# A change to a kernel

A Trainium2 kernel in raw Bass. Each change is traced through the code before it is run; then its result is given, and at the end why.

## The inputs

From the reference program:

~~~python
kernel_name = 'mk_vit_tower_d2_tok_img768_r4_bea04e'
~~~

The reference program's inputs, by name, type and shape:

~~~text
x: float32 [32, 96, 96, 3]
L0_tok_gamma: float32 [3840]
L0_tok_beta: float32 [3840]
L0_tok_W: float32 [3840, 192]
L0_tok_b: float32 [192]
L0_attn_Wq: float32 [192, 192]
L0_attn_bq: float32 [192]
L0_attn_Wk: float32 [192, 192]
L0_attn_bk: float32 [192]
L0_attn_Wv: float32 [192, 192]
L0_attn_bv: float32 [192]
L0_ffn_gate_w: float32 [16, 192]
L0_ffn_shared_wg: float32 [2, 192, 768]
L0_ffn_shared_wu: float32 [2, 192, 768]
L0_ffn_shared_wd: float32 [2, 768, 192]
L0_ffn_wg: float32 [16, 192, 768]
L0_ffn_wu: float32 [16, 192, 768]
L0_ffn_wd: float32 [16, 768, 192]
L1_attn_w_q: float32 [192, 768]
L1_attn_w_k: float32 [192, 768]
L1_attn_w_v: float32 [192, 768]
L1_attn_w_o: float32 [768, 192]
L1_attn_b_o: float32 [192]
L1_ffn_router_w: float32 [8, 192]
L1_ffn_Wg: float32 [8, 768, 192]
L1_ffn_Wu: float32 [8, 768, 192]
L1_ffn_Wd: float32 [8, 192, 768]
~~~

## The kernel

This version passes the check below. Parts that the changes do not touch are left out, as marked.

~~~python
import numpy as np
import concourse.bass as bass
from concourse import mybir
from concourse.alu_op_type import AluOpType as ALU
ACT = mybir.ActivationFunctionType
AX = mybir.AxisListType
F32 = mybir.dt.float32
BF16 = mybir.dt.bfloat16
F16 = mybir.dt.float16
U32 = mybir.dt.uint32
BATCH, IMG, CH, PATCH, D = 32, 96, 3, 16, 192
SIDE = IMG // PATCH
# ... lines 13 to 16 left out
G = PER * SEQ
NT = -(-BATCH // PER)
PAD_TOKENS = NT * G
LAST = TOKENS - (NT - 1) * G
KD = 96
TAP_CHUNKS = 8
HEADS = 12
HD = (16, 64)
INNER = (HEADS * HD[0], HEADS * HD[1])
HIDDEN = 768
HC = HIDDEN // 128
EXPERTS = (16, 8)
BT = 96
BLOCK = 2 * BT
# ... lines 31 to 33 left out
MASKED = -(2.0 ** 100)
X_SCALE, W_SCALE = 16.0, 64.0
XW = 1 / (X_SCALE * W_SCALE)
QKV_SCALE = 16.0
P_SCALE = 4096.0
def tap_table():
# ... lines 40 to 46 left out
    rows, counts = [], []
    for n, taps in sorted(classes.items()):
        taps = taps + [None] * (-len(taps) % TAP_CHUNKS)
        for i in range(0, len(taps), TAP_CHUNKS):
            rows.append(taps[i:i + TAP_CHUNKS])
            counts.append(n)
    return rows, counts
TAPS, TAP_COUNTS = tap_table()
TP = len(TAPS)
C_IDENT = 0
# ... lines 57 to 60 left out
C_THRESH = C_IOTA_B + max(BLOCKS)
N_THRESH = -(-TOKENS // BLOCK)
C_PIDX = C_THRESH + N_THRESH
# ... lines 64 to 70 stand in the diff
    c[:, C_IDENT:C_IDENT + 128] = np.eye(128)
    c[:, C_UPPER:C_UPPER + G] = p[:, None] < np.arange(G)[None, :]
    c[:, C_ONES:C_ONES + 128] = 1
    c[:, C_IOTA_E:C_IOTA_E + max(EXPERTS)] = np.arange(max(EXPERTS))
    c[:, C_IOTA_B:C_IOTA_B + max(BLOCKS)] = np.arange(max(BLOCKS))
    c[:, C_THRESH:C_THRESH + N_THRESH] = BLOCK * np.arange(N_THRESH)
    c[:, C_PIDX] = p
    c[LAST:, C_INVALID + NT - 1] = 100
# ... lines 79 to 85 stand in the diff
    def sb(name, shape, dt=F32):
        return nc.alloc_sbuf_tensor(name, shape, dt)
    def sem(name):
# ... lines 89 to 91 left out
    ps = nc.alloc_psum_tensor("ps", [128, 8, 512], F32)
    cst = sb("cst", [128, C_ALL])
    h = sb("h", [G, NT, D])
# ... lines 95 to 101 stand in the diff
    rstd = sb("rstd", [G, NT])
    var = sb("var", [G, NT])
    rinv = sb("rinv", [G, NT])
    ident = cst[:, C_IDENT:C_IDENT + 128]
    ones = cst[:, C_ONES:C_ONES + 128]
    big = sb("big", [128, TAP_CHUNKS * 5 * D])
    w5_sb = big[:TP, :].rearrange("p (c g n) -> p c g n", c=TAP_CHUNKS, g=5)
# ... lines 109 to 121 left out
    ah, al = sb("ah", [128, 2, W_COLS[1]], F16), sb("al", [128, 2, W_COLS[1]], F16)
# ... lines 123 to 127 left out
    qkh = work[:, 0:o_qkl].bitcast(F16).rearrange("p (q n) -> p q n", q=4)
    qkl = work[:, o_qkl:o_prob].bitcast(F16).rearrange("p (q n) -> p q n", q=4)
    prob = work[:G, o_prob:o_pth].rearrange("p (n t) -> p n t", n=HEADS)
    pth = work[:G, o_pth:o_ptl].bitcast(F16).rearrange("p (n t) -> p n t", n=HEADS)
    ptl = work[:G, o_ptl:o_ctx].bitcast(F16).rearrange("p (n t) -> p n t", n=HEADS)
# ... lines 133 to 138 stand in the diff
    rs = sb("rs", [G, HEADS])
    graw = [sb(f"graw{l}", [KD, 2, EXPERTS[l]]) for l in range(2)]
    gh = [sb(f"gh{l}", [KD, 2, EXPERTS[l]], F16) for l in range(2)]
    gl = [sb(f"gl{l}", [KD, 2, EXPERTS[l]], F16) for l in range(2)]
    wraw = sb("wraw", [KD, 4, HIDDEN])
    half = 4 * HIDDEN // 2
    wah = [shared[:KD, s * half:(s + 1) * half].bitcast(F16).rearrange("p (q n) -> p q n", q=4) for s in range(2)]
    wal = [shared[:KD, (2 + s) * half:(3 + s) * half].bitcast(F16).rearrange("p (q n) -> p q n", q=4)
# ... lines 147 to 172 left out
    xgh, xgl = sb("xgh", [KD, 2, 2, BLOCK], F16), sb("xgl", [KD, 2, 2, BLOCK], F16)
# ... lines 174 to 176 left out
    hsh = big[:, 0:HC * 4 * G].rearrange("p (m t) -> p m t", m=HC)
    yg = big[:G, 0:2 * NT * D].rearrange("p (k t n) -> p k t n", k=2, t=NT)
# ... lines 179 to 185 left out
    s_const_set, s_zfill, s_setup, s_weff = sem("s_const_set"), sem("s_zfill"), sem("s_setup"), sem("s_weff")
    s_const_ps, s_crow, s_crep, s_cs = sem("s_const_ps"), sem("s_crow"), sem("s_crep"), sem("s_cs")
# ... lines 188 to 193 left out
    A = [{n: sem(f"a{l}_{n}") for n in a_names + (("ctp", "cte", "op") if l else ())} for l in range(2)]
    m_names = ("lgp", "oh", "cnt", "ex", "exr", "idx", "scat", "comb", "ydone")
    M = [{n: sem(f"m{l}_{n}") for n in m_names + (() if l else ("gup", "silu", "mul", "dnp", "dne"))}
         for l in range(2)]
    b_names = ("tp", "teh", "te", "wh", "wl", "gu", "sl", "hm", "dn", "ye")
    B = [{n: sem(f"b{l}_{n}") for n in b_names} for l in range(2)]
    w_in = [sems(f"b{l}_w", 4) for l in range(2)]
    xg_in, wd_in, y_out, g_y = ([sems(f"b{l}_{n}", 2) for l in range(2)] for n in ("xg", "wd", "yo", "gy"))
# ... lines 202 to 224 left out
    def wait_from(eng, s, value):
        if not isinstance(value, int) or value > 0:
            eng.wait_ge(s, value)
# ... lines 228 to 231 left out
    with block:
        @block.sync
        def _(sp):
# ... lines 235 to 238 left out
            sp.dma_start(cst[:, :], const).then_inc(s_const, 16)
# ... lines 240 to 259 left out
            for l in range(2):
# ... lines 261 to 276 left out
                def step(n, s, k, more):
# ... lines 278 to 281 left out
                    if isinstance(n, int) and n == 0:
# ... lines 283 to 286 left out
                    if not isinstance(n, int) or n >= 1:
                        load_down(n - 1, 1 - s)
                    if not isinstance(n, int) or n >= 3:
                        store_y(n - 3, 1 - s)
                over_blocks(pairs, step)(sp)
# ... lines 292 to 297 left out
            for t in range(NT):
                rows = G if t < NT - 1 else LAST
                sp.wait_ge(M[1]["comb"], t + 1)
                sp.dma_start(out[t * G:t * G + rows, :], h[:rows, t, :]).then_inc(s_out, 16)
            sp.wait_ge(s_out, 16 * NT)
        @block.gpsimd
        def _(pool):
            constants = [(zero[:, :], 0.0), (xh[KD:, :, :], 0.0), (xh[KD:KD + 1, 1, :], X_SCALE), (xl[KD:, :, :], 0.0)]
            for l in range(2):
                constants += [(vh[l][:, :, HD[l]:], QKV_SCALE), (vl[l][:, :, HD[l]:], 0.0)]
            for n, (to, value) in enumerate(constants):
                nc.gpsimd.memset(to, value).then_inc(s_const_set, 1)
                pool.wait_ge(s_const_set, n + 1)
            pool.wait_ge(t_in[1], 16)
            pool.dma_start(araw[0], a0_w).then_inc(s_attw[0], 16)
            for l, src in ((0, gate0), (1, gate1)):
# ... lines 314 to 319 stand in the diff
                    pool.wait_ge(t_in[n % 2], 16 * (n // 2 + 1))
                pool.dma_start(slots_dram[lo:lo + 768, :].rearrange("(p r) n -> p (r n)", r=6), zero[:, :]
                               ).then_inc(s_zfill, 16)
            splits = 0
            def split(high, low, raw, done):
                nonlocal splits
                splits += 1
                nc.gpsimd.tensor_scalar(raw, raw, W_SCALE, None, ALU.mult).then_inc(s_high, 1)
                pool.wait_ge(s_high, 2 * splits - 1)
                nc.gpsimd.tensor_copy(high, raw).then_inc(s_high, 1)
                pool.wait_ge(s_high, 2 * splits)
                nc.gpsimd.tensor_tensor(low, raw, high, ALU.subtract).then_inc(done, 1)
# ... lines 332 to 346 left out
            for l in range(2):
# ... lines 348 to 351 left out
                for t in range(NT):
                    rows = G if t < NT - 1 else LAST
                    for k in range(2):
                        nc.gpsimd.indirect_dma_start(
                            out=slots_dram, out_offset=bass.IndirectOffsetOnAxis(ap=slot_i[:rows, k, t:t + 1], axis=0),
                            in_=xn[:rows, t, :], in_offset=None).then_inc(m["scat"], 16)
# ... lines 358 to 360 left out
                for t in range(NT):
                    for k in range(2):
                        if t:
                            pool.wait_ge(g_y[l][k], 16 * t)
                        nc.gpsimd.indirect_dma_start(
# ... lines 366 to 371 stand in the diff
            n = 0
            for c in range(TAP_CHUNKS):
                if c % 2 == 0:
                    pe.wait_ge(s_w5[c // 2], 16)
                for g in range(5):
                    mm = nc.tensor.matmul(ps[:1, 5, 0:D], b5_sb[:, c, g:g + 1], w5_sb[:, c, g, :],
                                          start=n == 0, stop=n == 5 * TAP_CHUNKS - 1)
                    n += 1
            mm.then_inc(s_const_ps, 1)
            pe.wait_ge(s_const, 16)
            pe.wait_ge(s_weff, 1)
            def tile(t, s, k):
                pe.wait_ge(t_in[s], 16 * (k + 1))
                pe.wait_ge(t_h[s], k)
                for c in range(TAP_CHUNKS):
                    nc.tensor.matmul(ps[:G, s, 0:D + 1], xc[:, s, c, :], weff[:, c, :],
                                     start=c == 0, stop=c == TAP_CHUNKS - 1)
                pe.wait_ge(t_red[s], k + 1)
                nc.tensor.matmul(ps[:G, s, D + 1:D + 2], xss[:, s, :], cst[:TP, C_COUNT:C_COUNT + 1],
                                 start=True, stop=True).then_inc(t_mm[s], 1)
# ... lines 392 to 399 left out
            def product(out, left, right, start, stop):
                for n, (a, b) in enumerate(((0, 0), (0, 1), (1, 0))):
                    mm = nc.tensor.matmul(out, left[a], right[b], start=start and n == 0, stop=stop and n == 2)
                return mm
            def turn(i):
                for t in range(NT):
# ... lines 406 to 408 left out
                    for c in range(2):
                        mm = nc.tensor.transpose(ps[:KD, t % 4, c * G:(c + 1) * G],
                                                 xn[:, t, c * KD:(c + 1) * KD], ident[:G, :G])
                    mm.then_inc(n_tp, 1)
# ... lines 413 to 422 stand in the diff
                    else:
                        pe.wait_ge(a["qkl"], sets * g + q - 1)
                    for j in range(3):
                        n = 3 * q + j
                        for c in range(2):
                            mm = product(ps[:, 4 + q % 2, j * G:(j + 1) * G],
                                         [w[:, c, n * 128:(n + 1) * 128] for w in (ah, al)],
                                         [x[:, c, bass.ds(g * G, G)] for x in (xh, xl)], c == 0, c == 1)
                    mm.then_inc(a["qkp"], 1)
                def project_v(g):
                    pe.wait_ge(a["qkl"], sets * (g + 1))
                    w, o = INNER[l] // (l + 1), 2 * 384 * (l + 1)
                    for b in range(l + 1):
                        for c in range(2):
                            mm = product(ps[:G, 4 + b, 0:w], [x[:, c, bass.ds(g * G, G)] for x in (xh, xl)],
# ... lines 438 to 482 stand in the diff
                    if not isinstance(g, int) or g < NT - 1:
                        pe.wait_ge(a["ve"], g + 2)
                    for j in range(6):
                        mm = nc.tensor.transpose(ps[:, 4 + j // 3, (j % 3) * G:(j % 3 + 1) * G],
                                                 ctx[:, j * 128:(j + 1) * 128], ident[:G, :G])
                        if j % 3 == 2:
                            mm.then_inc(a["ctp"], 1)
                def project_out(g):
                    for j in range(6):
                        if j == 0:
                            pe.wait_ge(a["cte"], 2 * g + 2)
# ... lines 494 to 501 stand in the diff
                    if more:
                        for q in range(2):
                            if before:
                                pe.wait_ge(a["cte"], 2 * g - 1 + q)
# ... lines 506 to 521 stand in the diff
                body(0, True, True)
                with pe.Fori(1, NT - 1) as g:
                    body(g, True)
                body(NT - 1, False)
# ... lines 526 to 529 left out
            def experts(l):
                m, b = M[l], B[l]
                E = EXPERTS[l]
                pe.wait_ge(s_gate_split, 2)
                for t in range(NT):
                    for c in range(2):
                        mm = product(ps[:G, 0, t * E:(t + 1) * E],
                                     [x[:KD, c, t * G:(t + 1) * G] for x in (xh, xl)],
                                     (gh[l][:, c, :], gl[l][:, c, :]), c == 0, c == 1)
                mm.then_inc(m["lgp"], 1)
                pe.wait_ge(m["oh"], 1)
                nc.tensor.matmul(ps[:G, 4, 0:NT * E], cst[:G, C_UPPER:C_UPPER + G],
# ... lines 542 to 546 left out
                if l == 0:
# ... lines 548 to 550 left out
                    def down(e, gi):
                        nonlocal ny
                        pe.wait_ge(m["mul"], HC * (3 * e + gi + 1))
                        for j, t in enumerate(GROUPS[gi]):
                            if ny >= 4:
                                pe.wait_ge(m["dne"], ny - 3)
                            for q in range(HC):
                                mm = nc.tensor.matmul(ps[:G, 4 + ny % 4, 0:D], hsh[:, q, j * G:(j + 1) * G],
                                                      wd[:, e, q, :], start=q == 0, stop=q == HC - 1)
                            mm.then_inc(m["dnp"], 1)
                            ny += 1
                    for e in range(2):
                        for gi, tiles in enumerate(GROUPS):
                            lo, w = tiles[0] * G, len(tiles) * G
                            pe.wait_ge(s_shared_split, 4 * (e + 1))
                            for q in range(HC):
                                if n >= 2:
                                    pe.wait_ge(m["mul"], n - 1)
                                for u in range(2):
                                    for c in range(2):
                                        mm = product(ps[:, 2 * (n % 2) + u, 0:w],
                                                     [m_[:, 2 * c + u, q * 128:(q + 1) * 128] for m_ in (wah[e], wal[e])],
                                                     [x[:KD, c, lo:lo + w] for x in (xh, xl)], c == 0, c == 1)
                                mm.then_inc(m["gup"], 1)
# ... lines 575 to 577 left out
                def turn_x(n, s, k):
                    pe.wait_ge(xg_in[l][s], 16 * (k + 1))
                    wait_from(pe, b["te"], n - 1)
                    for c in range(2):
                        for j in range(2):
                            mm = nc.tensor.transpose(ps[:KD, 4 + s, c * BLOCK + j * BT:c * BLOCK + (j + 1) * BT],
                                                     xg[:, s, j, c * KD:(c + 1) * KD], ident[:BT, :BT])
                    mm.then_inc(b["tp"], 1)
                def gate_up(n, s, k):
                    pe.wait_ge(b["wl"], 4 * (n + 1))
                    pe.wait_ge(b["te"], n + 1)
                    for third in range(3):
                        pair = (s + third) % 2
                        wait_from(pe, b["hm"], 3 * n + third - 1)
                        for u in range(2):
                            for i in range(2):
                                q = 2 * third + i
                                for c in range(2):
                                    mm = product(ps[:, 2 * pair + u, i * BLOCK:(i + 1) * BLOCK],
                                                 [w[:, 2 * c + u, q * 128:(q + 1) * 128] for w in (wah[s], wal[s])],
                                                 (xgh[:, s, c, :], xgl[:, s, c, :]), c == 0, c == 1)
                        mm.then_inc(b["gu"], 1)
                def down_y(n, s, k):
# ... lines 601 to 603 left out
                    for j in range(2):
                        for q in range(HC):
                            mm = nc.tensor.matmul(ps[:BT, 6 + s, j * D:(j + 1) * D], hb[:, s, q, j * BT:(j + 1) * BT],
                                                  wd[:, s, q, :], start=q == 0, stop=q == HC - 1)
                    mm.then_inc(b["dn"], 1)
                def step(n, s, k, more):
# ... lines 610 to 624 left out
        def _(act):
# ... lines 626 to 646 left out
            def evacuate_turned(i):
                for t in range(NT):
                    act.wait_ge(n_tp, NT * i + t + 1)
                    nc.scalar.mul(xh[:KD, :, t * G:(t + 1) * G],
                                  ps[:KD, t % 4, 0:2 * G].rearrange("p (c t) -> p c t", c=2), X_SCALE
                                  ).then_inc(n_xh, 1)
            def split_piece(l, n, s, p, used):
                act.wait_ge(w_in[l][p], 16 * (n + 1))
                used()
# ... lines 656 to 666 stand in the diff
                    w = HEADS // (l + 1)
                    for b in range(l + 1):
                        op = nc.scalar.mul(vh[l][:, b * w:(b + 1) * w, 0:HD[l]],
                                           ps[:G, 4 + b, 0:w * HD[l]].rearrange("p (h d) -> p h d", h=w),
                                           XW * QKV_SCALE)
                    op.then_inc(a["vh"], 1)
                def take_context(g):
                    for i in range(2):
# ... lines 675 to 706 stand in the diff
                body(0, True, True)
                with act.Fori(1, NT - 1) as g:
                    body(g, True)
# ... lines 710 to 712 left out
            def experts(l):
                m, b = M[l], B[l]
                E = EXPERTS[l]
# ... lines 716 to 718 left out
                if l == 0:
                    n = 0
                    for e in range(2):
                        for tiles in GROUPS:
                            w = len(tiles) * G
                            for q in range(HC):
                                act.wait_ge(m["gup"], n + 1)
                                if n >= 2:
                                    act.wait_ge(m["mul"], n - 1)
                                nc.scalar.activation(silu[:, n % 2, 0:w], ps[:, 2 * (n % 2), 0:w], ACT.Silu,
                                                     scale=XW
# ... lines 730 to 733 left out
                def free(n):
                    if isinstance(n, int) and n < 2:
# ... lines 736 to 739 left out
                def take_x(n, s):
                    act.wait_ge(b["tp"], n + 1)
                    free(n)
                    nc.scalar.mul(xgh[:, s, :, :].rearrange("p c t -> p (c t)"), ps[:KD, 4 + s, 0:2 * BLOCK], X_SCALE
# ... lines 744 to 755 left out
                def step(n, s, k, more):
# ... lines 757 to 763 left out
                    if not isinstance(n, int) or n >= 1:
# ... lines 765 to 768 left out
                over_blocks(pairs, step)(act)
# ... lines 770 to 778 left out
        def _(dve):
            count = [0]
            def link(op, before=None):
                op.then_inc(dve_own, 1)
                if before is None:
                    count[0] += 1
                    dve.wait_ge(dve_own, count[0])
                else:
                    dve.wait_ge(dve_own, before + 1)
            dve.wait_ge(s_gamma, 16)
            for c in range(0, TAP_CHUNKS, 2):
                dve.wait_ge(s_w5[c // 2], 16)
                dve.wait_ge(s_fold, c + 2)
                for g in range(1, 5):
                    for cc in (c, c + 1):
                        op = nc.vector.scalar_tensor_tensor(out=weff[:, cc, 0:D], in0=w5_sb[:, cc, g, :],
                                                            scalar=g5_sb[:, cc, g:g + 1], in1=weff[:, cc, 0:D],
                                                            op0=ALU.mult, op1=ALU.add)
                    link(op)
            dve.wait_ge(s_const, 16)
            nc.vector.tensor_copy(weff[:, :, D:D + 1],
# ... lines 800 to 806 stand in the diff
            def tile(t, s, k):
                dve.wait_ge(t_sq[s], k + 1)
                dve.wait_ge(t_mm[s], k)
                nc.vector.tensor_reduce(xss[:, s, :], xsq[:, s, :, :].rearrange("p c t -> p t c"), AX.X, ALU.add
                                        ).then_inc(t_red[s], 1)
            alternating(dve, 0, NT, tile)
            def inverse_root(n):
                link(nc.vector.reciprocal(rinv[:, :], var[:, :]))
                dve.sem_inc(s_var, 1)
                dve.wait_ge(s_root, n)
                link(nc.vector.tensor_tensor(rinv[:, :], rstd[:, :], rstd[:, :], ALU.mult))
                link(nc.vector.tensor_tensor(rinv[:, :], rinv[:, :], var[:, :], ALU.mult))
                link(nc.vector.tensor_scalar(rinv[:, :], rinv[:, :], -0.5, 1.5, ALU.mult, ALU.add))
                link(nc.vector.tensor_tensor(rstd[:, :], rstd[:, :], rinv[:, :], ALU.mult))
# ... lines 821 to 825 left out
            link(nc.vector.tensor_scalar(tst[:, :, :], tst[:, :, :], 1.0 / FEATURES, None, ALU.mult))
            link(nc.vector.tensor_tensor(var[:, :], tst[:, :, 0], tst[:, :, 0], ALU.mult))
            link(nc.vector.tensor_tensor(var[:, :], tst[:, :, 1], var[:, :], ALU.subtract))
            link(nc.vector.tensor_scalar(var[:, :], var[:, :], TOK_EPS, None, ALU.add))
            inverse_root(1)
            link(nc.vector.scalar_tensor_tensor(out=shift[:, :], in0=tst[:, :, 0], scalar=-1.0, in1=rstd[:, :],
                                                op0=ALU.mult, op1=ALU.mult))
            for t in range(NT):
                op = nc.vector.scalar_tensor_tensor(out=h[:, t, :], in0=h[:, t, :], scalar=rstd[:, t:t + 1],
                                                    in1=cs_sb[:, 1, :], op0=ALU.mult, op1=ALU.add)
            link(op)
            for t in range(NT):
                op = nc.vector.scalar_tensor_tensor(out=h[:, t, :], in0=cs_sb[:, 0, :], scalar=shift[:, t:t + 1],
                                                    in1=h[:, t, :], op0=ALU.mult, op1=ALU.add)
            link(op)
            def split_piece(l, n, s, p):
                dve.wait_ge(B[l]["wh"], 4 * n + p + 1)
                nc.vector.scalar_tensor_tensor(out=wal[s][:, p, :], in0=wraw[:, p, :], scalar=W_SCALE,
                                               in1=wah[s][:, p, :], op0=ALU.mult, op1=ALU.subtract
                                               ).then_inc(B[l]["wl"], 1)
            def normalise(i):
# ... lines 847 to 854 left out
                for t in range(NT):
                    nc.vector.tensor_scalar(xn[:, t, :], h[:, t, :], mv[:, t, 0:1], rstd[:, t:t + 1],
                                            ALU.subtract, ALU.mult).then_inc(n_xn, 1)
                for t in range(NT):
                    dve.wait_ge(n_xh, NT * i + t + 1)
                    nc.vector.scalar_tensor_tensor(
                        out=xl[:KD, :, t * G:(t + 1) * G],
                        in0=ps[:KD, t % 4, 0:2 * G].rearrange("p (c t) -> p c t", c=2), scalar=X_SCALE,
                        in1=xh[:KD, :, t * G:(t + 1) * G], op0=ALU.mult, op1=ALU.subtract).then_inc(n_xt, 1)
                if i == 2:
                    dve.wait_ge(s_wo, 32)
                    link(nc.vector.tensor_tensor(h[:, :, :], h[:, :, :],
                                                 bo[:, :].unsqueeze(1).to_broadcast([G, NT, D]), ALU.add))
# ... lines 868 to 879 stand in the diff
                    for b in range(l + 1):
                        op = nc.vector.scalar_tensor_tensor(
                            out=vl[l][:, b * w:(b + 1) * w, 0:hd],
                            in0=ps[:G, 4 + b, 0:w * hd].rearrange("p (h d) -> p h d", h=w),
# ... lines 884 to 890 stand in the diff
                def take_out(g):
                    dve.wait_ge(a["op"], g + 1)
# ... lines 893 to 925 stand in the diff
                                            ).then_inc(a["ctx"], 1)
                    if l == 0:
                        dve.wait_ge(a["ctx"], g + 1)
                        nc.vector.tensor_tensor(row(g), row(g), ctx[:, 0:D], ALU.add).then_inc(a["out"], 1)
                    if more:
                        take_v(g + 1)
                for q in range(sets):
                    take_qk(0, q)
# ... lines 934 to 940 left out
                count[0] = first_own + own_n * NT
                dve.wait_ge(a["out"], NT)
            def route(l):
                m, E, NB = M[l], EXPERTS[l], BLOCKS[l]
                iota_e = cst[:, C_IOTA_E:C_IOTA_E + E]
                dve.wait_ge(m["lgp"], 1)
                link(nc.vector.tensor_scalar(lg[:, :, 0:E], ps[:G, 0, 0:NT * E].rearrange("p (t e) -> p t e", e=E),
                                             XW, None, ALU.mult))
# ... lines 949 to 951 left out
                nc.vector.tensor_tensor(tmp[:, 0, :, 0:E], lg[:, :, 0:E],
                                        m8[:, :, 0:1].to_broadcast([G, NT, E]), ALU.subtract)
                nc.vector.tensor_tensor(pw[:, 1, :], m8[:, :, 1], m8[:, :, 0], ALU.subtract).then_inc(m["ex"], 1)
# ... lines 955 to 957 left out
                for k in range(2):
                    op = nc.vector.tensor_tensor(idxf[:, k, :], i8[:, :, k], cst[:G, C_INVALID:C_INVALID + NT], ALU.add)
                link(op)
                for k in range(2):
                    op = nc.vector.tensor_tensor(oh[:, k, :, 0:E], iota_e[:G, :].unsqueeze(1).to_broadcast([G, NT, E]),
                                                 idxf[:, k, :].unsqueeze(2).to_broadcast([G, NT, E]), ALU.is_equal)
# ... lines 964 to 1014 left out
            def experts(l):
                m, b = M[l], B[l]
                route(l)
                if l == 0:
                    n = ny = 0
                    for e in range(2):
                        for gi, tiles in enumerate(GROUPS):
                            w = len(tiles) * G
                            for q in range(HC):
# ... lines 1024 to 1027 left out
                                nc.vector.scalar_tensor_tensor(out=hsh[:, q, 0:w], in0=ps[:, 2 * (n % 2) + 1, 0:w],
                                                               scalar=XW, in1=silu[:, n % 2, 0:w], op0=ALU.mult,
                                                               op1=ALU.mult).then_inc(m["mul"], 1)
# ... lines 1031 to 1042 left out
                def take_x(n, s):
                    dve.wait_ge(b["teh"], n + 1)
                    nc.vector.scalar_tensor_tensor(out=xgl[:, s, :, :].rearrange("p c t -> p (c t)"),
                                                   in0=ps[:KD, 4 + s, 0:2 * BLOCK], scalar=X_SCALE,
                                                   in1=xgh[:, s, :, :].rearrange("p c t -> p (c t)"),
                                                   op0=ALU.mult, op1=ALU.subtract).then_inc(b["te"], 1)
                def multiply(n, s, third):
# ... lines 1050 to 1052 left out
                    nc.vector.scalar_tensor_tensor(
                        out=hb[:, s, 2 * third:2 * third + 2, :].rearrange("p q t -> p (q t)"),
                        in0=ps[:, 2 * pair + 1, 0:2 * BLOCK], scalar=XW, in1=silu[:, pair, 0:2 * BLOCK],
                        op0=ALU.mult, op1=ALU.mult).then_inc(b["hm"], 1)
                def step(n, s, k, more):
# ... lines 1058 to 1068 left out
                for t in range(NT):
                    for k in range(2):
# ... lines 1071 to 1075 left out
                        else:
                            op.then_inc(m["comb"], 1)
                dve.wait_ge(m["comb"], NT)
# ... lines 1079 to 1083 left out
def kernel(**inputs):
# ... lines 1085 to 1089 left out
    def parts(w):
# ... lines 1091 to 1094 left out
    for p, row in enumerate(TAPS):
# ... lines 1096 to 1108 left out
    for p, row in enumerate(TAPS):
# ... lines 1110 to 1153 left out
~~~

## The check

Each version is built for the chip and then run in the instruction-level simulator with its race detector on. The run must end, and the outputs must be finite and agree with the reference within bounds. A version can fail by a data race, a semaphore race, a deadlock, NaN or inf, wrong values, a read of memory that it has not written, or a refusal by the build. The simulator fills memory that was never written with NaN and refuses most reads of bytes that still belong to an earlier tile.

## Change 1, to the kernel above

~~~diff
--- before.py
+++ after.py
@@ -64,7 +64,7 @@
 C_INVALID = C_PIDX + 1
 C_COUNT = C_INVALID + NT
 C_MASK = C_COUNT + 1
-C_ALL = C_MASK + 3 * G
+C_ALL = C_MASK + 4 * G
 def shape_constants():
     c = np.zeros((128, C_ALL), np.float32)
     p = np.arange(128)
@@ -79,7 +79,7 @@
     c[:TP, C_COUNT] = TAP_COUNTS
     image = np.arange(G) // SEQ
     other = image[:, None] != image[None, :]
-    c[:G, C_MASK:] = np.tile(np.where(other, MASKED, 0.0), (1, 3))
+    c[:G, C_MASK:] = np.tile(np.where(other, MASKED, 0.0), (1, 4))
     return c
 def program(nc, const, xcol, w5, gamma5, beta5, tok_b, a0_w, a1_w, a1_wo, a1_bo, gate0, gate1,
             sh_wa, sh_wd, e0_wa, e0_wd, e1_wa, e1_wd, slots_dram, out):
@@ -95,7 +95,7 @@
     xn = sb("xn", [G, NT, D])
     xh, xl = sb("xh", [128, 2, PAD_TOKENS], F16), sb("xl", [128, 2, PAD_TOKENS], F16)
     identb = sb("identb", [G, G], BF16)
-    maskb = sb("maskb", [G, 3 * G], BF16)
+    maskb = sb("maskb", [G, 4 * G], BF16)
     zero = sb("zero", [128, 6 * D])
     st6 = sb("st6", [G, NT, 6])
     mv = sb("mv", [G, NT, 2])
@@ -133,6 +133,8 @@
     ctx = work[:G, o_ctx:o_ctxT]
     ctxT = work[:, o_ctxT:o_ctxT + 6 * G].rearrange("p (j t) -> p j t", j=6)
     araw = [work[:, 0:2 * w].rearrange("p (c n) -> p c n", c=2) for w in W_COLS]
+    kdh, kdl = ([big[:, p * 6 * G:(p + 1) * 6 * G].bitcast(F16).rearrange("p (c h t) -> p c h t", c=3 * (l + 1), t=G)
+                 for l in range(2)] for p in range(2))
     vh = [sb(f"vh{l}", [G, HEADS, HD[l] + 1], F16) for l in range(2)]
     vl = [sb(f"vl{l}", [G, HEADS, HD[l] + 1], F16) for l in range(2)]
     mx = sb("mx", [G, HEADS])
@@ -314,6 +316,9 @@
                 pool.dma_start(graw[l][:, :, :], src).then_inc(s_gatew, 16)
             pool.dma_start(wo[:, :, :], a1_wo).then_inc(s_wo, 16)
             pool.dma_start(bo[:, :], a1_bo).then_inc(s_wo, 16)
+            pool.wait_ge(s_weff, 1)
+            pool.wait_ge(s_const_ps, 1)
+            nc.gpsimd.memset(big[:, 0:12 * G], 0.0).then_inc(s_const_set, 1)
             for lo in range(0, SLOTS, 6 * 128):
                 n = lo // 768 + 2
                 if n < NT:
@@ -366,6 +371,9 @@
                             out=yg[:, k, t, :], out_offset=None, in_=slots_dram,
                             in_offset=bass.IndirectOffsetOnAxis(ap=slot_i[:, k, t:t + 1], axis=0)
                             ).then_inc(g_y[l][k], 16)
+                if l == 0:
+                    pool.wait_ge(m["comb"], NT)
+                    nc.gpsimd.memset(big[:, 0:12 * G], 0.0).then_inc(s_const_set, 1)
         @block.tensor
         def _(pe):
             pe.wait_ge(s_beta, 16)
@@ -413,10 +421,9 @@
                 pe.wait_ge(n_xt, NT * (i + 1))
             def attention(l):
                 a, hd, sets = A[l], HD[l], 2 * (l + 1)
-                per = 4 // (l + 1)
                 pe.wait_ge(s_att_split, l + 1)
                 pe.wait_ge(s_setup, 1)
-                pe.wait_ge(s_const_set, 8)
+                pe.wait_ge(s_const_set, 9 + l)
                 def project_qk(g, q):
                     if q < 2:
                         wait_from(pe, a["ve"], g)
@@ -438,45 +445,38 @@
                                          [m[:, c, o + b * w:o + (b + 1) * w] for m in (ah, al)],
                                          c == 0, c == 1)
                     mm.then_inc(a["vp"], 1)
-                def scores(g, half):
-                    if half == 0:
+                def scores(g, i):
+                    if i == 0:
                         pe.wait_ge(a["qkl"], sets * (g + 1))
-                    wait_from(pe, a["ptl"], 2 * g - 1 + half if not isinstance(g, int) or g else 0)
-                    for b in (2 * half, 2 * half + 1):
-                        nc.tensor.matmul(ps[:G, b, 0:3 * G], identb[:, :], maskb[:, :], start=True, stop=False,
-                                         skip_group_check=True)
-                    for pos in range(3):
-                        for b in (2 * half, 2 * half + 1):
-                            head = 4 * pos + b
-                            chunk, r = head // per, (head % per) * (128 // per)
-                            qs, js = chunk // 3, chunk % 3
-                            for i, (x, y) in enumerate(((qkh, qkh), (qkh, qkl), (qkl, qkh))):
-                                mm = nc.tensor.matmul(ps[:G, b, pos * G:(pos + 1) * G],
-                                                      x[r:r + hd, qs, js * G:(js + 1) * G],
-                                                      y[r:r + hd, sets // 2 + qs, js * G:(js + 1) * G],
-                                                      start=False, stop=pos == 2 and i == 2,
-                                                      skip_group_check=True)
+                    wait_from(pe, a["ptl"], 3 * g - 2 + i if not isinstance(g, int) or g else 0)
+                    nc.tensor.matmul(ps[:G, i, 0:4 * G], identb[:, :], maskb[:, :], start=True, stop=False,
+                                     skip_group_check=True)
+                    for c in range(l + 1):
+                        chunk = (l + 1) * i + c
+                        qs, js, w = chunk // 3, chunk % 3, 4 * G // (l + 1)
+                        for n, (x, y) in enumerate(((qkh, kdh), (qkh, kdl), (qkl, kdh))):
+                            mm = nc.tensor.matmul(ps[:G, i, c * w:(c + 1) * w], x[:, qs, js * G:(js + 1) * G],
+                                                  y[l][:, chunk, :, :].rearrange("p h t -> p (h t)"),
+                                                  start=False, stop=n == 2 and c == l, skip_group_check=True)
                     mm.then_inc(a["score"], 1)
-                def turn_probs(g, half):
-                    pe.wait_ge(a["exp"], 2 * g + 1 + half)
-                    for n in range(6 * half, 6 * half + 6):
-                        b, pos = n // 3, n % 3
-                        mm = nc.tensor.transpose(ps[:G, b, pos * G:(pos + 1) * G], prob[:, n, :], ident[:G, :G])
+                def turn_probs(g, i):
+                    pe.wait_ge(a["exp"], 3 * g + 1 + i)
+                    for j in range(4):
+                        mm = nc.tensor.transpose(ps[:G, i, j * G:(j + 1) * G], prob[:, 4 * i + j, :], ident[:G, :G])
                     mm.then_inc(a["ptp"], 1)
-                def mix(g, half):
-                    pe.wait_ge(a["ptl"], 2 * g + 1 + half)
-                    if half == 0:
+                def mix(g, i):
+                    pe.wait_ge(a["ptl"], 3 * g + 1 + i)
+                    if i == 0:
                         pe.wait_ge(a["ve"], g + 1)
                         wait_from(pe, a["ctx"], g)
                         if l == 1:
                             wait_from(pe, a["out"], g)
                     per_bank = HEADS // (l + 1)
-                    for n in range(6 * half, 6 * half + 6):
-                        head = 4 * (n % 3) + n // 3
+                    for head in range(4 * i, 4 * i + 4):
                         o = (head % per_bank) * (hd + 1)
-                        mm = product(ps[:G, 6 + head // per_bank, o:o + hd + 1], (pth[:, n, :], ptl[:, n, :]),
+                        mm = product(ps[:G, 6 + head // per_bank, o:o + hd + 1], (pth[:, head, :], ptl[:, head, :]),
                                      (vh[l][:, head, :], vl[l][:, head, :]), True, True)
-                    if half:
+                    if i == 2:
                         mm.then_inc(a["pv"], 1)
                 def turn_context(g):
                     pe.wait_ge(a["ctx"], g + 1)
@@ -494,8 +494,8 @@
                         mm = nc.tensor.matmul(ps[:G, 6, 0:D], ctxT[:, j, :], wo[:, j, :], start=j == 0, stop=j == 5)
                     mm.then_inc(a["op"], 1)
                 def body(g, more, first=False):
-                    scores(g, 0)
-                    scores(g, 1)
+                    for i in range(3):
+                        scores(g, i)
                     before = l == 1 and not first
                     if before:
                         turn_context(g - 1)
@@ -506,16 +506,15 @@
                             project_qk(g + 1, q)
                     if before:
                         project_out(g - 1)
-                    turn_probs(g, 0)
-                    if more and l == 1:
-                        project_qk(g + 1, 2)
-                    turn_probs(g, 1)
-                    if more and l == 1:
-                        project_qk(g + 1, 3)
+                    for i in range(3):
+                        turn_probs(g, i)
+                        if more and l == 1 and i < 2:
+                            project_qk(g + 1, 2 + i)
                     mix(g, 0)
                     if more:
                         project_v(g + 1)
                     mix(g, 1)
+                    mix(g, 2)
                 for q in range(sets):
                     project_qk(0, q)
                 project_v(0)
@@ -656,11 +655,21 @@
                 nc.scalar.mul(wah[s][:, p, :], wraw[:, p, :], W_SCALE).then_inc(B[l]["wh"], 1)
             def attention(l):
                 a, sets = A[l], 2 * (l + 1)
+                def head_rows(k, q):
+                    step, c = 32 * (l + 1), 3 * (q - l - 1)
+                    return [(slice(step * j, step * j + step), k[step * j:step * j + step, c:c + 3, j, :])
+                            for j in range(128 // step)]
                 def take_qk(g, q):
                     if q == 0:
-                        wait_from(act, a["score"], 2 * g)
+                        wait_from(act, a["score"], 3 * g)
                     act.wait_ge(a["qkp"], sets * g + q + 1)
-                    nc.scalar.mul(qkh[:, q, :], ps[:, 4 + q % 2, 0:3 * G], XW * QKV_SCALE).then_inc(a["qkh"], 1)
+                    if q > l:
+                        for rows, to in head_rows(kdh[l], q):
+                            op = nc.scalar.mul(to, ps[rows, 4 + q % 2, 0:3 * G].rearrange("p (c t) -> p c t", c=3),
+                                               XW * QKV_SCALE)
+                    else:
+                        op = nc.scalar.mul(qkh[:, q, :], ps[:, 4 + q % 2, 0:3 * G], XW * QKV_SCALE)
+                    op.then_inc(a["qkh"], 1)
                 def take_v(g):
                     act.wait_ge(a["vp"], g + 1)
                     wait_from(act, a["pv"], g)
@@ -675,32 +684,32 @@
                         act.wait_ge(a["ctp"], 2 * g + 1 + i)
                         nc.scalar.copy(ctxT[:, 3 * i:3 * i + 3, :].rearrange("p j t -> p (j t)"),
                                        ps[:, 4 + i, 0:3 * G]).then_inc(a["cte"], 1)
-                def exponentials(g, half):
-                    act.wait_ge(a["sub"], 2 * g + 1 + half)
-                    part = prob[:, 6 * half:6 * half + 6, :]
+                def exponentials(g, i):
+                    act.wait_ge(a["sub"], 3 * g + 1 + i)
+                    part = prob[:, 4 * i:4 * i + 4, :]
                     nc.scalar.activation(part, part, ACT.Exp, scale=float(HD[l]) ** -0.5 / QKV_SCALE ** 2
                                          ).then_inc(a["exp"], 1)
                 def take_probs(g, i):
                     if i == 0:
                         wait_from(act, a["pv"], g)
-                    act.wait_ge(a["ptp"], 2 * g + 1 + i)
-                    nc.scalar.mul(pth[:, 6 * i:6 * i + 6, :].rearrange("p (b j) t -> p b (j t)", b=2),
-                                  ps[:G, 2 * i:2 * i + 2, 0:3 * G], P_SCALE).then_inc(a["pth"], 1)
+                    act.wait_ge(a["ptp"], 3 * g + 1 + i)
+                    nc.scalar.mul(pth[:, 4 * i:4 * i + 4, :].rearrange("p j t -> p (j t)"),
+                                  ps[:G, i, 0:4 * G], P_SCALE).then_inc(a["pth"], 1)
                 def body(g, more, first=False):
                     if l == 1 and not first:
                         take_context(g - 1)
-                    for half in range(2):
-                        exponentials(g, half)
-                        if more:
-                            take_qk(g + 1, half)
-                    for half in range(2):
-                        take_probs(g, half)
-                        if more and l == 1:
-                            take_qk(g + 1, 2 + half)
+                    for i in range(3):
+                        exponentials(g, i)
+                        if more and i < 2:
+                            take_qk(g + 1, i)
+                    for i in range(3):
+                        take_probs(g, i)
+                        if more and l == 1 and i < 2:
+                            take_qk(g + 1, 2 + i)
                     if more:
                         take_v(g + 1)
                 act.wait_ge(s_setup, 1)
-                act.wait_ge(s_const_set, 8)
+                act.wait_ge(s_const_set, 9 + l)
                 for q in range(sets):
                     take_qk(0, q)
                 take_v(0)
@@ -800,7 +809,7 @@
                                   cst[:TP, C_COUNT:C_COUNT + 1].unsqueeze(2).to_broadcast([TP, TAP_CHUNKS, 1])
                                   ).then_inc(s_weff, 1)
             nc.vector.tensor_copy(identb[:, :], cst[:G, C_IDENT:C_IDENT + G])
-            nc.vector.tensor_copy(maskb[:, :], cst[:G, C_MASK:C_MASK + 3 * G]).then_inc(s_setup, 1)
+            nc.vector.tensor_copy(maskb[:, :], cst[:G, C_MASK:C_MASK + 4 * G]).then_inc(s_setup, 1)
             dve.wait_ge(s_const_ps, 1)
             dve.wait_ge(s_tokb, 16)
             nc.vector.tensor_tensor(crow[:, :], ps[:1, 5, 0:D], tokb_sb[:, :], ALU.add).then_inc(s_crow, 1)
@@ -868,12 +877,23 @@
             def attention(l):
                 a, hd, sets = A[l], HD[l], 2 * (l + 1)
                 dve.wait_ge(s_setup, 1)
-                dve.wait_ge(s_const_set, 8)
+                dve.wait_ge(s_const_set, 9 + l)
+                def head_rows(k, q):
+                    step, c = 32 * (l + 1), 3 * (q - l - 1)
+                    return [(slice(step * j, step * j + step), k[step * j:step * j + step, c:c + 3, j, :])
+                            for j in range(128 // step)]
                 def take_qk(g, q):
                     dve.wait_ge(a["qkh"], sets * g + q + 1)
-                    nc.vector.scalar_tensor_tensor(out=qkl[:, q, :], in0=ps[:, 4 + q % 2, 0:3 * G],
-                                                   scalar=XW * QKV_SCALE, in1=qkh[:, q, :], op0=ALU.mult,
-                                                   op1=ALU.subtract).then_inc(a["qkl"], 1)
+                    if q > l:
+                        for (rows, to), (_, high) in zip(head_rows(kdl[l], q), head_rows(kdh[l], q)):
+                            op = nc.vector.scalar_tensor_tensor(
+                                out=to, in0=ps[rows, 4 + q % 2, 0:3 * G].rearrange("p (c t) -> p c t", c=3),
+                                scalar=XW * QKV_SCALE, in1=high, op0=ALU.mult, op1=ALU.subtract)
+                    else:
+                        op = nc.vector.scalar_tensor_tensor(out=qkl[:, q, :], in0=ps[:, 4 + q % 2, 0:3 * G],
+                                                            scalar=XW * QKV_SCALE, in1=qkh[:, q, :], op0=ALU.mult,
+                                                            op1=ALU.subtract)
+                    op.then_inc(a["qkl"], 1)
                 def take_v(g):
                     dve.wait_ge(a["vh"], g + 1)
                     w = HEADS // (l + 1)
@@ -884,7 +904,7 @@
                             scalar=XW * QKV_SCALE, in1=vh[l][:, b * w:(b + 1) * w, 0:hd], op0=ALU.mult,
                             op1=ALU.subtract)
                     op.then_inc(a["ve"], 1)
-                own_n = 3
+                own_n = 4
                 first_own = count[0]
                 def row(g):
                     return h[:, bass.ds(g, 1), :].rearrange("p a n -> p (a n)")
@@ -893,33 +913,32 @@
                     nc.vector.tensor_tensor(row(g), ps[:G, 6, 0:D], row(g), ALU.add).then_inc(a["out"], 1)
                 def body(g, more, first=False):
                     own = first_own + own_n * g
-                    for half in range(2):
-                        banks = slice(2 * half, 2 * half + 2)
-                        scores = ps[:G, banks, 0:3 * G].rearrange("p b (j t) -> p b j t", j=3)
-                        maxima = mx[:, 6 * half:6 * half + 6].rearrange("p (b j) -> p b j", b=2)
-                        dve.wait_ge(a["score"], 2 * g + 1 + half)
-                        link(nc.vector.tensor_reduce(maxima, scores, AX.X, ALU.max), own + half)
-                        nc.vector.tensor_tensor(
-                            prob[:, 6 * half:6 * half + 6, :].rearrange("p (b j) t -> p b j t", b=2), scores,
-                            maxima.unsqueeze(3).to_broadcast([G, 2, 3, G]), ALU.subtract).then_inc(a["sub"], 1)
-                        if more:
-                            take_qk(g + 1, half)
+                    for i in range(3):
+                        scores = ps[:G, i, 0:4 * G].rearrange("p (j t) -> p j t", j=4)
+                        maxima = mx[:, 4 * i:4 * i + 4]
+                        dve.wait_ge(a["score"], 3 * g + 1 + i)
+                        link(nc.vector.tensor_reduce(maxima, scores, AX.X, ALU.max), own + i)
+                        nc.vector.tensor_tensor(prob[:, 4 * i:4 * i + 4, :], scores,
+                                                maxima.unsqueeze(2).to_broadcast([G, 4, G]), ALU.subtract
+                                                ).then_inc(a["sub"], 1)
+                        if more and i < 2:
+                            take_qk(g + 1, i)
                     if l == 1 and not first:
                         take_out(g - 1)
-                    for i in range(2):
-                        dve.wait_ge(a["pth"], 2 * g + 1 + i)
+                    for i in range(3):
+                        dve.wait_ge(a["pth"], 3 * g + 1 + i)
                         nc.vector.scalar_tensor_tensor(
-                            out=ptl[:, 6 * i:6 * i + 6, :].rearrange("p (b j) t -> p b (j t)", b=2),
-                            in0=ps[:G, 2 * i:2 * i + 2, 0:3 * G], scalar=P_SCALE,
-                            in1=pth[:, 6 * i:6 * i + 6, :].rearrange("p (b j) t -> p b (j t)", b=2),
+                            out=ptl[:, 4 * i:4 * i + 4, :].rearrange("p j t -> p (j t)"),
+                            in0=ps[:G, i, 0:4 * G], scalar=P_SCALE,
+                            in1=pth[:, 4 * i:4 * i + 4, :].rearrange("p j t -> p (j t)"),
                             op0=ALU.mult, op1=ALU.subtract).then_inc(a["ptl"], 1)
-                        if more and l == 1:
+                        if more and l == 1 and i < 2:
                             take_qk(g + 1, 2 + i)
                     dve.wait_ge(a["pv"], g + 1)
                     nb = l + 1
                     got = ps[:G, 6:6 + nb, 0:HEADS // nb * (hd + 1)].rearrange("p b (h d) -> p b h d", d=hd + 1)
                     rv = rs[:, :].rearrange("p (b h) -> p b h", b=nb)
-                    link(nc.vector.reciprocal(rv, got[:, :, :, hd]), own + 2)
+                    link(nc.vector.reciprocal(rv, got[:, :, :, hd]), own + 3)
                     cv = ctx[:, 0:INNER[l]].rearrange("p (b h d) -> p b h d", b=nb, d=hd)
                     nc.vector.tensor_tensor(cv, got[:, :, :, 0:hd],
                                             rv.unsqueeze(3).to_broadcast([G, nb, HEADS // nb, hd]), ALU.mult
~~~

### Trace

1. Hunks in order.
- `C_ALL`, the mask tile and `maskb` grow from 3G to 4G columns.
- New views `kdh`, `kdl` lie over `big` columns 0 to 12G.
- Pool gains a memset of `big[:, 0:12 * G]` after `s_weff` and `s_const_ps`, and another after `comb` of layer 0. Both increment `s_const_set`.
- PE waits for `9 + l`. `scores`, `turn_probs` and `mix` go from two halves to three steps, `scores` and `turn_probs` from banks 0-3 to banks 0-2.
- ACT `take_qk` writes K into head blocks. The counts of `score`, `exp` and `pth` become 3 per tile.
- DVE `take_qk` writes the low part of K into head blocks, and the counts of `sub` and `ptl` become 3 per tile; `own_n` is 4.

2. Sizes. SIDE is 6. With 36 tokens an image and three images in a tile, G = 108 and NT = 11 (the line setting PER is left out). 4G = 432 fp32 = 1728 B, inside a 2 KiB bank, and a 432-column moving operand is within 512. `c[:G, C_MASK:]` is 4G wide and the tile has four repeats. SBUF grows by 432 + 216 = 648 B per partition; the total cannot be formed here.

3. Views. `big[:, 0:6G].bitcast(F16)` holds 12G halves. For l=0, c=3 gives h=4; for l=1, c=6 gives h=2. `kdl` starts at 6G, so the memset to 12G covers both on 128 partitions, and fp32 zero is fp16 zero.

4. Does the first memset hit live `w5_sb`? The constant matmuls read it before `mm.then_inc(s_const_ps, 1)`. DVE reads it up to the link before `then_inc(s_weff, 1)`, and its own waits on `s_fold` reach c+2 = 8, covering the fold's reader. PE waited for each `s_w5`, so the loads have landed. Both waits stand before the memset, so it is ordered. Lines 109 to 121 are left out and could alias `big`; nothing printed does before attention.

5. Can those waits block Pool for ever? `s_weff` needs `s_gamma`, `s_w5`, `s_fold` and `s_const`. `s_const` is a DMA of SP; who feeds the others is not printed, but no printed Pool line after the memset does. No printed cycle appears.

6. Counts of `s_const_set`: `constants` has 4 + 2*2 = 8 entries, the first memset makes 9, the second 10. Attention 0 waits for 9, attention 1 for 10. Each increment follows the one before through a Pool wait, so no other increment can meet either wait.

7. Second memset: `yg` overlays `big[:G, 0:4224]` and `hsh` columns 0 to 2592. DVE increments `comb` on the last op reading `yg` of a tile, and Pool waits for NT. `hsh` was read by PE `down`, whose results feed the combination. Attention 1 cannot touch `kdh[1]` before count 10. During attention 0, `hsh` is not yet written: DVE waits for `silu`, which ACT increments after its wait for `gup`, which PE issues after all its score matmuls, and matmuls complete in program order. Closed.

8. Head blocks. l=0, q=1: step 32, c=0, four blocks at partitions 0, 32, 64, 96. l=1, q=2 and 3: step 64, c=0 and 3, two blocks. PSUM `[step, 3, G]` matches `k[rows, c:c+3, j, :]`. DVE's inputs are one PSUM and one SBUF operand, so the warning on two SBUF inputs in different quadrants does not apply. ACT writes fp16 to SBUF, so the PSUM narrow-write trap is not met.

9. Is the score the same sum? For head 4i+h of l=0 the chunk is i; the moving block h is zero outside rows 32h to 32h+31. For l=1 the chunk is 2i+c, w = 216, and columns c*216 + h*108 hold head 4i+2c+h. Rows 16 to 31 of each l=0 block are now contracted as well. They come from the padding columns of `a0_w`, whose host code is left out; 128-column chunks for 16-wide heads imply built padding, and zero there gives the old value. This is a residual risk, not a shown fault.

10. Accumulation flags. The mask matmul has `start=True` over all 432 columns. The Trainium skill's PSUM page states that this clears the bank's bits and then sets those written, so the `start=False` products add. Only one group is open in bank i.

11. WAR on `kdh`. `take_qk(g+1, 0)` waits for `score` at 3(g+1), all three steps of tile g; later ACT writes follow on its FIFO. DVE writes `kdl` after `qkh`. PE reads after `qkl` at sets*(g+1). The increment sits on the last block op only, which in-order execution on ACT and DVE supports.

12. Score banks. `scores(g,i)` waits for `ptl` at 3g-2+i: g=1 gives 1, 2, 3; g=5 gives 14 and bank 0's last reader (tile 4) is count 13 for i=0, since 3*5-2 = 13; the 14 belongs to i=1. g=10 gives 28 to 30. Each equals 3(g-1)+i+1, so bank i has been read by both engines. `turn_probs(g,i)` waits for `exp` at 3g+1+i, which follows `sub`, hence both DVE reads of that bank.

13. Other buffers. `pth` is rewritten after `pv` at g, which is now incremented at i=2, after the last head. `mix` reads heads 4i to 4i+3, after `ptl` at 3g+1+i. Head order is natural in `prob`, `pth` and `vh`. For l=1, heads 4 to 7 span banks 6 and 7, offsets `(head % 6) * 65`; the maximum is 390 columns. `prob` is rewritten after DVE's wait on `pv`.

14. Own links. Each body links three reductions at own+0 to own+2 and the reciprocal at own+3: four, matching `own_n` and `count[0]`.

15. Deadlock, l=1, middle g. PE: three scores, context, projections 0 and 1, turn 0, projection 2, turn 1, projection 3, turn 2, mix 0, `project_v`. ACT: exp 0, qk 0, exp 1, qk 1, exp 2, then probs 0, qk 2, probs 1, qk 3, probs 2, v. DVE: sub 0, qk 0, sub 1, qk 1, sub 2, out, ptl 0, qk 2, ptl 1, qk 3, ptl 2. `project_v(g+1)` needs `qkl` at 4(g+2), reached before DVE needs `pth` 3g+3, and turn 2 is already issued. Projection 2 needs `qkl` 4(g+1)+1, given by qk 0. For g=10 all `more` branches drop. No cycle.

16. Hidden consumers of `score`, `ptl` or `exp` with an old factor of 2 cannot be ruled out; all printed ones are converted. The riskiest new access is the score matmul's read of the off-diagonal zeros in `big`, closed by `pe.wait_ge(s_const_set, 9 + l)` with memsets behind `s_weff`/`s_const_ps` and `comb`. The forecast is a pass.

Verdict before the run: it passes the check (chance of passing: 83 in 100).

### Result

The version passed the check.

## Why change 1 passed

A near version failed with a data race:

~~~text
PsumBankConflict: PSUM bank conflict (core 0): PE WRITE(ps) and the earlier PE WRITE(ps) both use PSUM bank 0, partitions 0-31, and nothing orders them: the earlier instruction is PE instruction #3462 and engine PE is only synchronized with PE instructions through #3448. PSUM collision: two Tensor Engine matmuls from different row tiles (stationary operands at SBUF partitions 0 and 64, tiling mode 64x128) write the same PSUM bank quadrant (partitions 0-107 and 0-107) without ordering. The PE array runs different row tiles of one tiling mode concurrently; on trn2 this is NRT error 1004 (PSUM_COLLISION) at 4 or more fp32 columns per matmul and silently wrong sums at 1-2 columns.
[cut]
~~~

From that version to this one:

~~~diff
--- before.py
+++ after.py
@@ -134,6 +134,6 @@
     ctxT = work[:, o_ctxT:o_ctxT + 6 * G].rearrange("p (j t) -> p j t", j=6)
     araw = [work[:, 0:2 * w].rearrange("p (c n) -> p c n", c=2) for w in W_COLS]
-    kdh = big[:, 0:6 * G].bitcast(F16).rearrange("p (c h t) -> p c h t", c=3, h=4)
-    kdl = big[:, 6 * G:12 * G].bitcast(F16).rearrange("p (c h t) -> p c h t", c=3, h=4)
+    kdh, kdl = ([big[:, p * 6 * G:(p + 1) * 6 * G].bitcast(F16).rearrange("p (c h t) -> p c h t", c=3 * (l + 1), t=G)
+                 for l in range(2)] for p in range(2))
     vh = [sb(f"vh{l}", [G, HEADS, HD[l] + 1], F16) for l in range(2)]
     vl = [sb(f"vl{l}", [G, HEADS, HD[l] + 1], F16) for l in range(2)]
@@ -372,4 +372,7 @@
                             in_offset=bass.IndirectOffsetOnAxis(ap=slot_i[:, k, t:t + 1], axis=0)
                             ).then_inc(g_y[l][k], 16)
+                if l == 0:
+                    pool.wait_ge(m["comb"], NT)
+                    nc.gpsimd.memset(big[:, 0:12 * G], 0.0).then_inc(s_const_set, 1)
         @block.tensor
         def _(pe):
@@ -421,5 +424,5 @@
                 pe.wait_ge(s_att_split, l + 1)
                 pe.wait_ge(s_setup, 1)
-                pe.wait_ge(s_const_set, 9)
+                pe.wait_ge(s_const_set, 9 + l)
                 def project_qk(g, q):
                     if q < 2:
@@ -449,20 +452,11 @@
                     nc.tensor.matmul(ps[:G, i, 0:4 * G], identb[:, :], maskb[:, :], start=True, stop=False,
                                      skip_group_check=True)
-                    for n, parts in enumerate(((0, 0), (0, 1), (1, 0))):
-                        x = (qkh, qkl)[parts[0]]
-                        if l == 0:
-                            y = (kdh, kdl)[parts[1]]
-                            mm = nc.tensor.matmul(ps[:G, i, 0:4 * G], x[:, 0, i * G:(i + 1) * G],
-                                                  y[:, i, :, :].rearrange("p h t -> p (h t)"),
-                                                  start=False, stop=n == 2, skip_group_check=True)
-                            continue
-                        y = (qkh, qkl)[parts[1]]
-                        for j in range(4):
-                            chunk, r = (4 * i + j) // 2, (j % 2) * hd
-                            qs, js = chunk // 3, chunk % 3
-                            mm = nc.tensor.matmul(ps[:G, i, j * G:(j + 1) * G],
-                                                  x[r:r + hd, qs, js * G:(js + 1) * G],
-                                                  y[r:r + hd, 2 + qs, js * G:(js + 1) * G],
-                                                  start=False, stop=n == 2 and j == 3, skip_group_check=True)
+                    for c in range(l + 1):
+                        chunk = (l + 1) * i + c
+                        qs, js, w = chunk // 3, chunk % 3, 4 * G // (l + 1)
+                        for n, (x, y) in enumerate(((qkh, kdh), (qkh, kdl), (qkl, kdh))):
+                            mm = nc.tensor.matmul(ps[:G, i, c * w:(c + 1) * w], x[:, qs, js * G:(js + 1) * G],
+                                                  y[l][:, chunk, :, :].rearrange("p h t -> p (h t)"),
+                                                  start=False, stop=n == 2 and c == l, skip_group_check=True)
                     mm.then_inc(a["score"], 1)
                 def turn_probs(g, i):
@@ -662,12 +656,15 @@
             def attention(l):
                 a, sets = A[l], 2 * (l + 1)
+                def head_rows(k, q):
+                    step, c = 32 * (l + 1), 3 * (q - l - 1)
+                    return [(slice(step * j, step * j + step), k[step * j:step * j + step, c:c + 3, j, :])
+                            for j in range(128 // step)]
                 def take_qk(g, q):
                     if q == 0:
                         wait_from(act, a["score"], 3 * g)
                     act.wait_ge(a["qkp"], sets * g + q + 1)
-                    if l == 0 and q == 1:
-                        for j in range(4):
-                            rows = slice(32 * j, 32 * j + 32)
-                            op = nc.scalar.mul(kdh[rows, :, j, :], ps[rows, 5, 0:3 * G].rearrange("p (c t) -> p c t", c=3),
+                    if q > l:
+                        for rows, to in head_rows(kdh[l], q):
+                            op = nc.scalar.mul(to, ps[rows, 4 + q % 2, 0:3 * G].rearrange("p (c t) -> p c t", c=3),
                                                XW * QKV_SCALE)
                     else:
@@ -713,5 +710,5 @@
                         take_v(g + 1)
                 act.wait_ge(s_setup, 1)
-                act.wait_ge(s_const_set, 9)
+                act.wait_ge(s_const_set, 9 + l)
                 for q in range(sets):
                     take_qk(0, q)
@@ -881,13 +878,16 @@
                 a, hd, sets = A[l], HD[l], 2 * (l + 1)
                 dve.wait_ge(s_setup, 1)
-                dve.wait_ge(s_const_set, 9)
+                dve.wait_ge(s_const_set, 9 + l)
+                def head_rows(k, q):
+                    step, c = 32 * (l + 1), 3 * (q - l - 1)
+                    return [(slice(step * j, step * j + step), k[step * j:step * j + step, c:c + 3, j, :])
+                            for j in range(128 // step)]
                 def take_qk(g, q):
                     dve.wait_ge(a["qkh"], sets * g + q + 1)
-                    if l == 0 and q == 1:
-                        for j in range(4):
-                            rows = slice(32 * j, 32 * j + 32)
+                    if q > l:
+                        for (rows, to), (_, high) in zip(head_rows(kdl[l], q), head_rows(kdh[l], q)):
                             op = nc.vector.scalar_tensor_tensor(
-                                out=kdl[rows, :, j, :], in0=ps[rows, 5, 0:3 * G].rearrange("p (c t) -> p c t", c=3),
-                                scalar=XW * QKV_SCALE, in1=kdh[rows, :, j, :], op0=ALU.mult, op1=ALU.subtract)
+                                out=to, in0=ps[rows, 4 + q % 2, 0:3 * G].rearrange("p (c t) -> p c t", c=3),
+                                scalar=XW * QKV_SCALE, in1=high, op0=ALU.mult, op1=ALU.subtract)
                     else:
                         op = nc.vector.scalar_tensor_tensor(out=qkl[:, q, :], in0=ps[:, 4 + q % 2, 0:3 * G],
~~~

The easiest place to break is two row tiles writing one PSUM bank. `scores` now packs four heads into bank `i`. The near version did this in layer 1 with `x[r:r + hd, ...]`, `r = (j % 2) * hd`. Its stationary operands therefore started at partitions 0 and 64 and wrote the same bank, which is the pair of row tiles the message names. The PSUM page states the same rule: different row tiles must not write one bank at once.

This version uses `x[:, qs, js * G:(js + 1) * G]`, all 128 rows, against `y[l][:, chunk, :, :]`. Each product is then one full-height row tile, and queue order is enough. The identity matmul starts at row 0 and contracts 108 rows, more than a 64-row tile.

The kernel before the change also sliced rows. There, `head = 4 * pos + b` gave each bank one `r` (layer 0: 32b; layer 1: 0 for even `b`, 64 for odd), so no bank saw two slices.

Full-height contraction needs zeros off the diagonal blocks. `head_rows` writes only those blocks. Before layer 1, Pool clears `big` after `pool.wait_ge(m["comb"], NT)`, since `hsh` and `yg` overlay it, and `9 + l` holds all three engines until then.

On a chip. No chip run of this version is shown, and a pass in the simulator leaves that open.

The trace in hindsight. The forecast was right, but the trace never asked about row tiles, the risk that broke the near version. Steps 9 and 10 describe the full-height matmuls without that reason; steps 6 and 7 do close the risk to the zeros.

Step 12 is false in "g=5 gives 14": 3*5-2+0 is 13 for bank 0, as its own sentence then says. Step 15's orders omit `project_out` on PE and `take_context` on ACT. Their waits are met by earlier work, so the conclusion stands.

Steps 2, 4, 5, 9 and 16 lean on left-out lines. In the simulated run the pass settles the SBUF total, the setup waits, hidden consumers of old counts, and that the padded query and key rows of layer 0 do no harm.

To carry over. When matmuls with operands sliced by partition are regrouped into PSUM banks, list the row tile of every write to each bank. If full-height operands with zero blocks replace the slices, check who clears those blocks after each reuse of the memory.
